# A change to a kernel

A Trainium2 kernel in raw Bass. Each change is traced through the code before it is run; then its result is given, and at the end why.

## The inputs

The reference program's inputs, by name, type and shape:

~~~text
x: float32 [16, 256, 256]
ctx_512: float32 [16, 256, 128]
L0_attn_Wq: float32 [256, 256]
L0_attn_Wk: float32 [256, 256]
L0_attn_Wv: float32 [256, 256]
L0_attn_lambda_params: float32 [4]
L0_attn_g1: float32 [256]
L0_attn_g2: float32 [16]
L0_attn_g3: float32 [256]
L0_attn_W1: float32 [256, 256]
L0_attn_W2: float32 [256, 256]
L0_xattn_Wq: float32 [256, 256]
L0_xattn_bq: float32 [256]
L0_xattn_Wk: float32 [128, 256]
L0_xattn_bk: float32 [256]
L0_xattn_Wv: float32 [128, 256]
L0_xattn_bv: float32 [256]
L0_ffn_wi: float32 [1024, 256]
L0_ffn_bi: float32 [1024]
L0_ffn_wo: float32 [256, 1024]
L0_ffn_bo: float32 [256]
L0_ffn_lora_A: float32 [8, 16, 256]
L0_ffn_lora_B: float32 [8, 1024, 16]
L0_ffn_gate_w: float32 [8, 256]
L0_ffn_gate_b: float32 [8]
~~~

## The kernel

This version passes the check below. Parts that the changes do not touch are left out, as marked.

~~~python
from contextlib import ExitStack
import numpy as np
import concourse.bass as bass
from concourse import mybir
F32 = mybir.dt.float32
F32R = mybir.dt.float32r
BF16 = mybir.dt.bfloat16
ALU = mybir.AluOpType
ACT = mybir.ActivationFunctionType
AX_X = mybir.AxisListType.X
P = 128
UNITS = 16
T = 256
TT = T // P
SU = UNITS // 2
ST = 2 * TT
SW = ST * P
D = 256
KD = D // P
H, HD = 16, 16
# ... lines 21 to 23 left out
SETS = 2
PG = P // (TG * SETS)
ROUNDS = 2
GR = PG // ROUNDS
# ... lines 28 to 30 left out
FT = FF // P
# ... lines 32 to 37 left out
class Unit:
    def __init__(self, pair, offset, least):
        self.pair, self.offset = pair, offset
        self.index = 2 * pair + offset
        self.slot = offset % 2
        self.turn = pair + offset // 2
        self.least = least
    def has(self, back):
        return self.least >= back
    def before(self, back):
        return Unit(self.pair, self.offset - back, self.least - back)
def nth(u, per_unit, k, loops=0):
    return u.index * per_unit + (k + loops * UNITS * per_unit)
def landed(u, dmas=1, loops=0):
    return u.turn * (16 * dmas) + 16 * dmas + loops * SLOT_FULL * dmas
def over_units(eng, units, stages):
    last = max(lag for lag, _ in stages)
    deepest = 4 if last <= 2 else 6
    assert last + 2 <= deepest and units % 2 == 0
    def step(t, pair=None):
        for lag, emit in stages:
            if pair is not None:
                emit(Unit(pair, t - lag, deepest - lag))
            elif 0 <= t - lag < units:
                emit(Unit(0, t - lag, t - lag))
    for t in range(deepest):
        step(t)
    with eng.Fori(deepest // 2, units // 2) as pair:
        for t in range(2):
            step(t, pair)
    for t in range(units, units + last):
        step(t)
def decoder(nc, x, ctx_512, Wq, Wk, Wv, lam, g1, g2, g3, W1, W2,
            xWq, xbq, xWk, xbk, xWv, xbv, wi, bi, wo, bo, lora_A, lora_B, gate_w, gate_b, out):
    assert x.shape == (UNITS, T, D)
    with ExitStack() as ctx:
# ... lines 74 to 76 left out
        def sem(name):
            assert name not in names
            names.add(name)
            return ctx.enter_context(nc.semaphore(name))
        pairs = [ctx.enter_context(nc.psum_tensor(f"banks{i}", [P, 2, 512], F32)) for i in range(4)]
        bank = [pairs[i // 2][:, i % 2] for i in range(8)]
# ... lines 83 to 97 left out
        g2row = sb("g2row", [P, H, HD])
# ... lines 99 to 101 left out
        bic = sb("bic", [P, FT])
# ... lines 103 to 113 left out
        qk_d = nc.dram_tensor("qk_scratch", (SU, ST, 2 * KD, HD, H // 2, P), F32).ap()
        v_d = nc.dram_tensor("v_scratch", (SU, SETS * TG, D, ST * PG), F32).ap()
# ... lines 116 to 127 left out
        with ExitStack() as a:
# ... lines 129 to 143 left out
            g2raw = sb("g2raw", [P, H, HD], F32, a)
# ... lines 145 to 165 left out
        with ExitStack() as a:
            below("project", PROJECT, a)
            xin = sb("xin", [P, 2, ST, D], F32, a)
            p_st = sb("p_st", [P, 2, ST, 6], F32, a)
            p_mv = sb("p_mv", [P, 2, ST, 2], F32, a)
            p_ve = sb("p_ve", [P, 2, ST], F32, a)
            p_rs = sb("p_rs", [P, 2, ST], F32, a)
            p_xn = sb("p_xn", [P, 2, ST, D], F32, a)
            p_xT = [pair(f"p_xT{i}", [P, KD, SW], a) for i in range(2)]
            p_exp = sb("p_exp", [P, 2, 512], F32, a)
            p_elu = sb("p_elu", [P, 2, 512], F32, a)
            p_qk = sb("p_qk", [P, 2, 2 * KD, SW], F32, a)
            p_v = sb("p_v", [P, 2, KD, SW], F32, a)
        p_in = [sem(f"p_in{i}") for i in range(2)]
        p_stats, p_var, p_ved, p_rstd = sem("p_stats"), sem("p_var"), sem("p_var_eps"), sem("p_rstd")
        p_norm, p_turned, p_hi, p_lo = sem("p_norm"), sem("p_turned"), sem("p_hi"), sem("p_lo")
        p_qkd, p_vd, p_negd, p_expd = sem("p_qkd"), sem("p_vd"), sem("p_negd"), sem("p_expd")
        p_elud, p_fin, p_vcopy = sem("p_elud"), sem("p_fin"), sem("p_vcopy")
        p_stored = [sem(f"p_stored{i}") for i in range(2)]
        s_mask = sem("masks_made")
        with ExitStack() as a:
            h_qk = sb("h_qk", [P, 2, 2 * H, P], F32, a)
            h_v = sb("h_v", [P, 2, HD, ST * PG], F32, a)
            h_sm = sb("h_sm", [P, ROUNDS, ST, 512], F32, a)
            h_wT = sb("h_wT", [P, 2, H, P], F32, a)
            h_wn = sb("h_wn", [P, 2, ST, D], F32, a)
        h_qkin = [sem(f"h_qkin{i}") for i in range(2)]
        h_vin = [sem(f"h_vin{i}") for i in range(2)]
        h_zeroed = sem("h_zeroed")
        h_sd, h_smd, h_ed, h_wTd, h_td, h_wnd = (sem(n) for n in ("h_scores", "h_masked", "h_values", "h_wT", "h_turned", "h_wn"))
        with ExitStack() as a:
            below("mix", MIX, a)
            m_w = sb("m_w", [P, 2, TT, D], F32, a)
            m_x = sb("m_x", [P, 2, TT, D], F32, a)
            m_sq = sb("m_sq", [P, TT, D], F32, a)
            m_ss = sb("m_ss", [P, TT * H], F32, a)
            m_ms = sb("m_ms", [P, 2, TT * H], F32, a)
            m_rh = sb("m_rh", [P, 2, TT * H], F32, a)
            m_n1 = sb("m_n1", [P, TT, D], F32, a)
            m_at = sb("m_at", [P, TT, D], F32, a)
            m_s3 = sb("m_s3", [P, TT], F32, a)
            m_m3 = sb("m_m3", [P, TT], F32, a)
            m_r3 = sb("m_r3", [P, TT], F32, a)
            m_t3 = sb("m_t3", [P, TT, D], F32, a)
            m_a2 = sb("m_a2", [P, 2, TT, D], F32, a)
# ... lines 211 to 215 left out
            brow = sb("brow", [P, D], F32, a)
# ... lines 217 to 224 left out
        with ExitStack() as a:
            borow = sb("borow", [P, D], F32, a)
            nbic = sb("nbic", [P, FT], F32, a)
# ... lines 228 to 276 left out
            f_xb = sb("f_xb", [P, 2, TT, D], F32, a)
            f_hT = pair("f_hT", [P, FT, T], a)
        c_xin = [sem(f"c_xin{i}") for i in range(2)]
        c_cin = [sem(f"c_cin{i}") for i in range(2)]
        c_stats, c_var, c_ved, c_rstd, c_nmrd, c_norm = (sem(n) for n in ("c_stats", "c_var", "c_var_eps", "c_rstd", "c_mean_rstd", "c_norm"))
        c_turned, c_hi, c_lo = sem("c_turned"), sem("c_hi"), sem("c_lo")
        c_xbd, c_rrd, c_rd = sem("c_xbd"), sem("c_rrd"), sem("c_rd")
        c_cturned, c_chi, c_clo = sem("c_cturned"), sem("c_chi"), sem("c_clo")
        c_cnhi, c_cnlo = sem("c_cnhi"), sem("c_cnlo")
        c_u, c_uhi, c_ulo = sem("c_u"), sem("c_uhi"), sem("c_ulo")
        c_s, c_mxd, c_mrd, c_nbd, c_pd, c_invd = sem("c_s"), sem("c_mxd"), sem("c_mrd"), sem("c_nbd"), sem("c_pd"), sem("c_invd")
        c_pturned, c_phi, c_plo = sem("c_pturned"), sem("c_phi"), sem("c_plo")
        c_o, c_ohi, c_olo = sem("c_o"), sem("c_ohi"), sem("c_olo")
        c_f, c_yd = sem("c_f"), sem("c_yd")
        f_stats, f_var, f_ved, f_rstd, f_nmrd, f_norm = (sem(n) for n in ("f_stats", "f_var", "f_var_eps", "f_rstd", "f_mean_rstd", "f_norm"))
        f_turned, f_hi, f_lo = sem("f_turned"), sem("f_hi"), sem("f_lo")
        f_la, f_lTd, f_ad_, f_lturned = sem("f_la"), sem("f_lTd"), sem("f_acopied"), sem("f_lturned")
        f_top1, f_exd, f_vsd, f_md = sem("f_top1"), sem("f_exd"), sem("f_vsd"), sem("f_md")
        f_mT, f_adm, f_adhi, f_adlo = sem("f_mT"), sem("f_adm"), sem("f_adhi"), sem("f_adlo")
        f_xbd, s_nbic = sem("f_xbd"), sem("bias_negated")
        s_bwide, s_brow, s_browd, s_borow = sem("bias_spread"), sem("bias_product"), sem("bias_row"), sem("out_bias")
        f_base, f_more, f_fed = sem("f_base"), sem("f_more"), sem("f_fed")
        f_h1d, f_hsd, f_hhi, f_hlo = sem("f_h1d"), sem("f_hsd"), sem("f_hhi"), sem("f_hlo")
        f_yd = sem("f_yd")
        def blocks(key, rows, k):
            return [nat[key][:, m, k * P:(k + 1) * P] for m in rows]
        jobs = []
        for k in range(KD):
            jobs.append((blocks("q", (0, 1), k) + blocks("k", (0, 1), k), wqkvT, ("heads", k), k))
        for k in range(KD):
            jobs.append((blocks("v", (0, 1), k), wqkvT, (k, 512, 768), k))
        for key, dst in (("w1", w1T), ("w2", w2T)):
            jobs.append((blocks(key, (0, 1), 0) + blocks(key, (0, 1), 1), dst, None, None))
        EARLY = len(jobs)
        QKV = 2 * KD
        for k in range(KD):
            for half in range(2):
                jobs.append((blocks("wi", range(4 * half, 4 * half + 4), k), wiT, (k, 512 * half, 512 * half + 512), None))
        for j in range(0, FT, 2):
# ... lines 316 to 321 left out
        def target(part, at):
            if at is None:
                return part[:, :, :].rearrange("p a b -> p (a b)")
            if at[0] == "heads":
                return part[:, at[1], 0:512].rearrange("p (c e h) -> p c h e", c=4, e=HD)
            if at[0] == "rows":
                return part[:, at[1]:at[1] + 2, :].rearrange("p a b -> p (a b)")
            if at[0] == "flat":
                return part[:, at[1]:at[1] + 512]
            return part[:, at[0], at[1]:at[2]]
        def from_bank(b, blks, at):
            turned = b[:, 0:len(blks) * P]
            if at is not None and at[0] == "heads":
                return turned.rearrange("p (c h e) -> p c h e", c=4, e=HD)
            return turned
        N_QKV, N_EARLY, N_SMALL, N_LATE, N_ROWS = 3, 5, 4, 4, 4
        f_chain = sem("f_chain")
        s_passed = sem("waits_passed")
        def apart(eng):
# ... lines 341 to 355 stand in the diff
            def first_two(load):
                for n in range(2):
                    load(Unit(0, n, n))
            def but_first_two(load):
                return lambda u: None if isinstance(u.index, int) and u.index < 2 else load(u)
            def with_last(emit, units=UNITS):
                return lambda u: emit() if isinstance(u.index, int) and u.index == units - 1 else None
            def load_x(u):
                if u.has(2):
                    sp.wait_ge(p_norm, nth(u, 1, -1))
                    apart(sp)
                sp.dma_start(xin[:, u.slot], x_s[u.index]).then_inc(p_in[u.slot], 16)
            loads = [(nat[k], w.rearrange("(m p) f -> p m f", p=P)) for k, w in
                     (("q", Wq), ("k", Wk), ("v", Wv), ("w1", W1), ("w2", W2), ("xq", xWq), ("xk", xWk), ("xv", xWv))]
            sp.dma_start(g1c[:, :], g1.rearrange("(k p) -> p k", p=P), allow_slow_non_contiguous=True).then_inc(s_w["g1"], 16)
            for n, (dst, src) in enumerate(loads):
# ... lines 372 to 380 left out
            small = [
                     (lamt[:, :], lam.rearrange("(a n) -> a n", a=1).broadcast_to([P, 4])),
                     (g2raw[:, 0, :], g2.rearrange("(a n) -> a n", a=1).broadcast_to([P, HD])),
# ... lines 384 to 389 left out
            rows = [
                     (g3row[:, :], g3.rearrange("(a n) -> a n", a=1).broadcast_to([P, D])),
                     (bvrow[:, :], xbv.rearrange("(a n) -> a n", a=1).broadcast_to([P, D])),
                     (gbrow[:, :], gate_b.rearrange("(a n) -> a n", a=1).broadcast_to([P, EX])),
                     (bic[:, :], bi.rearrange("(k p) -> p k", p=P))]
            for dst, src in rows:
                sp.dma_start(dst, src, allow_slow_non_contiguous=True).then_inc(s_w["rows"], 16)
            assert (len(loads), len(small), len(late)) == (N_QKV + N_EARLY, N_SMALL, N_LATE)
            assert len(rows) == N_ROWS
            def store_qkv(u):
                for c in range(2 * KD):
                    sp.wait_ge(p_fin, nth(u, 4, c + 1))
                    sp.dma_start(qk_d[u.index, :, c].rearrange("i e h t -> (e h) i t"),
                                 p_qk[:, u.slot, c].rearrange("p (i t) -> p i t", i=ST)).then_inc(p_stored[u.slot], 16)
                for b in range(KD):
# ... lines 405 to 420 stand in the diff
                for v in range(2):
                    if u.has(1):
                        sp.wait_ge(stored[v], nth(u, 16, 0))
                        apart(sp)
                    sp.dma_start(w_s[u.index, v], h_wn[:, u.slot, TT * v:TT * v + TT]).then_inc(stored[v], 16)
            def heads_of(n):
                def emit(u):
                    if not isinstance(u.index, int) or u.index != (1, SU - 1)[n]:
                        return
                    if n == 0:
                        sp.wait_ge(s_foldlo, 3)
                        sp.wait_ge(s_wlo, len(jobs))
                    load_qk(Unit(0, n, n))
                    load_v(Unit(0, n, n))
                return emit
            over_units(sp, SU, [(0, but_first_two(load_x)), (1, heads_of(1)), (2, store_qkv), (2, heads_of(0))])
            def load_w(u):
                if u.has(2):
                    sp.wait_ge(m_n1d, nth(u, 1, -1))
                    apart(sp)
                sp.wait_ge(stored[u.slot], landed(u))
                apart(sp)
                sp.dma_start(m_w[:, u.slot], tiles(w_d)[u.index]).then_inc(m_win[u.slot], 16)
            def start_mix():
                first_two(load_w)
            over_units(sp, SU, [(0, but_first_two(load_qk)), (0, but_first_two(load_v)), (2, with_last(start_mix, SU)), (4, store_w)])
            def load_mx(u):
                if u.has(2):
                    sp.wait_ge(m_xad, nth(u, 1, -1))
                apart(sp)
                sp.dma_start(m_x[:, u.slot], x_t[u.index]).then_inc(m_xin[u.slot], 16)
            def store_x1(u):
                sp.wait_ge(m_yd, nth(u, 1, 1))
                apart(sp)
                sp.dma_start(x1_t[u.index], m_y[:, u.slot]).then_inc(stored[u.slot], 16)
            def load_x1(u):
                if u.has(2):
                    sp.wait_ge(c_yd, nth(u, 2, -2))
                    apart(sp)
                sp.wait_ge(stored[u.slot], landed(u, 1, 1))
                apart(sp)
                sp.dma_start(c_x[:, u.slot], x1_t[u.index]).then_inc(c_xin[u.slot], 16)
            def load_context(u):
                if u.has(2):
                    sp.wait_ge(c_cnlo, nth(u, 1, -1))
                    apart(sp)
                    sp.wait_ge(c_cturned, nth(u, 1, -1))
                apart(sp)
                sp.dma_start(c_c[:, u.slot], ctx_t[u.index]).then_inc(c_cin[u.slot], 16)
# ... lines 470 to 473 left out
            over_units(sp, UNITS, [(0, but_first_two(load_w)), (2, load_mx), (2, with_last(start_tail)), (4, store_x1)])
            def store_out(u):
                sp.wait_ge(f_yd, nth(u, 2, 2))
                apart(sp)
                sp.dma_start(out_t[u.index], f_xb[:, u.slot]).then_inc(stored[u.slot], 16)
            over_units(sp, UNITS, [(0, but_first_two(load_x1)), (0, but_first_two(load_context)), (4, store_out)])
# ... lines 480 to 487 left out
        def _(pe):
# ... lines 489 to 525 left out
            def turn(dst, tile):
# ... lines 527 to 531 left out
            def turn_x(u):
# ... lines 533 to 535 left out
                for k in range(KD):
                    for i in range(ST):
# ... lines 538 to 550 left out
                                      lambda p: xT[p][:, k, :], k == 0, k == KD - 1)
                    ins.then_inc(p_qkd, 1)
                return emit
            def project_v(b):
                def emit(u):
                    if u.has(1):
                        pe.wait_ge(p_vcopy, nth(u, 2, b - 1))
                    xT = p_xT[u.slot]
                    for k in range(KD):
                        ins = product(pe, bank[6 + b][:, :], lambda p: wqkvT[p][:, k, 512 + b * P:512 + (b + 1) * P],
                                      lambda p: xT[p][:, k, :], k == 0, k == KD - 1)
                    ins.then_inc(p_vd, 1)
                return emit
            over_units(pe, SU, [(2, project(0)), (2, project(1)), (1, turn_x), (2, project(2)), (2, project(3)), (2, project_v(0)), (2, project_v(1))])
            pe.wait_ge(p_elud, 4 * SU)
            pe.wait_ge(p_vcopy, 2 * SU)
            def head_scores(r):
                def emit(u):
                    if r == 0:
                        pe.wait_ge(h_qkin[u.slot], landed(u, 2 * KD))
                    if r or u.has(1):
                        pe.wait_ge(h_smd, nth(u, 2 * ROUNDS, 2 * r))
                    for g in range(GR):
                        for c in range(SETS):
                            at = PG * c + GR * r + g
                            for i in range(ST):
                                rows = slice(32 * i, 32 * i + HD)
                                by_group = h_qk[rows, u.slot].rearrange("p (b h) (t g) -> p b g (h t)", b=2, t=TG)
                                ins = pe.matmul(bank[i][HT * c:HT * c + HT, g * HT:(g + 1) * HT],
                                                by_group[:, 1, at], by_group[:, 0, at], start=True, stop=True)
                    ins.then_inc(h_sd, 1)
                return emit
            def head_values(r):
                def emit(u):
                    if r == 0:
                        pe.wait_ge(h_vin[u.slot], landed(u, SETS))
                        if not u.has(1):
                            pe.wait_ge(h_zeroed, 1)
                    pe.wait_ge(h_smd, nth(u, 2 * ROUNDS, 2 * (r + 1)))
                    if r or u.has(1):
                        pe.wait_ge(h_wTd, nth(u, SETS * ROUNDS, SETS * r))
                    for g in range(GR):
                        for c in range(SETS):
                            for i in range(ST):
                                ins = pe.matmul(bank[4 + c][32 * i:32 * i + HD, g * HT:(g + 1) * HT],
# ... lines 596 to 600 left out
            def head_turn(q):
                def emit(u):
                    if q == 0:
                        pe.wait_ge(h_wTd, nth(u, SETS * ROUNDS, SETS * ROUNDS))
# ... lines 605 to 610 left out
            over_units(pe, SU, [(1, head_scores(0)), (2, head_values(1)), (3, head_turn(2)), (3, head_turn(3)),
                                (1, head_scores(1)), (1, head_values(0)), (2, head_turn(0)), (2, head_turn(1))])
            pe.wait_ge(h_wnd, 4 * SU)
# ... lines 614 to 619 left out
            ins.then_inc(s_brow, 1)
            def turn_attn(u):
# ... lines 622 to 624 left out
                turn(bank[u.slot], m_a2[:, u.slot]).then_inc(m_turned, 1)
# ... lines 626 to 645 left out
            over_units(pe, UNITS, [(4, hidden), (3, turn_attn), (4, mixed)])
            pe.wait_ge(m_yd, UNITS)
            def turn_cx(u):
                pe.wait_ge(c_norm, nth(u, 1, 1))
                pe.wait_ge(c_clo, nth(u, 1, 1))
                turn(bank[3], c_xn).then_inc(c_turned, 1)
            def turn_context(u):
                pe.wait_ge(c_cin[u.slot], landed(u))
# ... lines 654 to 674 left out
            def turn_p(u):
                pe.wait_ge(c_pd, nth(u, 2, 2))
                turn(bank[0], c_p).then_inc(c_pturned, 1)
# ... lines 678 to 692 left out
            def turn_f(u):
# ... lines 694 to 696 left out
                turn(bank[2], f_xn).then_inc(f_turned, 1)
# ... lines 698 to 721 left out
            def first(j):
                def emit(u):
# ... lines 724 to 726 left out
                    elif u.has(1):
# ... lines 728 to 764 left out
            over_units(pe, UNITS, [(4, fed(1)), (1, scores), (3, first(1)), (3, first(2)), (0, turn_context), (2, turn_f),
# ... lines 766 to 770 left out
        def _(act):
            act.wait_ge(s_w["g1"], 16)
            def high_parts(first, last):
                for n in range(first, last):
                    blks, dst, at, k = jobs[n]
                    act.wait_ge(s_turn, n + 1)
                    act.activation(target(dst[0], at), from_bank(bank[(n + 2) % 4], blks, at), ACT.Copy,
# ... lines 778 to 780 left out
            act.activation(flat(xqT[:, :, :]), bank[4][:, :], ACT.Copy).then_inc(s_foldc, 1)
            act.activation(flat(xkT[:, :, :]), bank[5][:, 0:2 * C], ACT.Copy).then_inc(s_foldc, 1)
# ... lines 783 to 786 left out
            act.activation(flat(mT[0][:, :, :]), bank[6][:, 0:2 * C], ACT.Copy).then_inc(s_folde, 1)
            act.activation(wbkrow[:, :], bank[7][:, 0:D], ACT.Copy).then_inc(s_folde, 1)
            act.activation(bqbk[:, :], bank[7][:, D:D + 1], ACT.Copy).then_inc(s_folde, 1)
            act.activation(bqk[:, :], bank[7][:, D + 8:D + 9], ACT.Copy).then_inc(s_folde, 1)
            act.activation(xwv[0][:, :], nat["xv"][:, 0, :], ACT.Copy).then_inc(s_folde, 1)
            high_parts(len(jobs) - 2, len(jobs))
            def p_split(u):
                if u.has(2):
                    act.wait_ge(p_vd, nth(u, 2, -2))
                for k in range(KD):
                    act.wait_ge(p_turned, nth(u, KD, k + 1))
                    act.activation(p_xT[u.slot][0][:, k, :], bank[k][:, :], ACT.Copy).then_inc(p_hi, 1)
            def p_exps(c):
                def emit(u):
                    act.wait_ge(p_qkd, nth(u, 4, c + 1))
                    if c >= 2 or u.has(1):
                        act.wait_ge(p_elud, nth(u, 4, c - 1))
                    act.activation(p_exp[:, c % 2], bank[2 + c][:, :], ACT.Relu, scale=-1.0).then_inc(p_negd, 1)
                    act.wait_ge(p_negd, nth(u, 4, c + 1))
                    act.activation(p_exp[:, c % 2], p_exp[:, c % 2], ACT.Exp, scale=-1.0).then_inc(p_expd, 1)
                return emit
            def p_values(b):
                def emit(u):
                    act.wait_ge(p_vd, nth(u, 2, b + 1))
                    if b == 0 and u.has(2):
                        act.wait_ge(p_stored[u.slot], u.turn * 96)
                    for c in range(SETS):
                        ins = act.activation(
                            p_v[:, u.slot, b, HT * TG * c:HT * TG * (c + 1)].rearrange("p (t i g) -> p t i g", t=TG, i=ST),
                            bank[6 + b][:, :].rearrange("p (i t s g) -> p s t i g", i=ST, t=TG, s=SETS)[:, c], ACT.Copy)
# ... lines 817 to 826 stand in the diff
                    if r == 0 and u.has(2):
                        act.wait_ge(h_td, nth(u, 4, -4))
                    to = h_wT[:, u.slot].rearrange("p h (t g) -> p (h t) g", t=TG)
                    for c in range(SETS):
                        act.activation(to[:, :, PG * c + GR * r:PG * c + GR * r + GR],
                                       bank[4 + c][:, :].rearrange("p (g x) -> p x g", g=GR), ACT.Copy).then_inc(h_wTd, 1)
                return emit
            def head_natural(q):
                def emit(u):
                    act.wait_ge(h_td, nth(u, 4, q + 1))
                    if q == 0 and u.has(2):
                        for v in range(2):
                            act.wait_ge(stored[v], nth(u, 16, -16))
                    to = h_wn[:, u.slot, :, 4 * q * HD:4 * (q + 1) * HD]
# ... lines 841 to 850 stand in the diff
                    act.wait_ge(m_ssd, nth(u, 1, 0))
                act.activation(flat(m_sq[:, :, :]), flat(m_w[:, u.slot]), ACT.Square).then_inc(m_sqd, 1)
            def m_squares3(u):
                act.wait_ge(m_atd, nth(u, 1, 1))
                if u.has(1):
                    act.wait_ge(m_m3d, nth(u, 1, 0))
                    act.wait_ge(m_t3d, nth(u, 2, 0))
                for i in range(TT):
                    act.activation(m_t3[:, i], m_at[:, i], ACT.Square, accum_out=m_s3[:, i:i + 1]).then_inc(m_s3d, 1)
            def m_split(u):
                act.wait_ge(m_turned, nth(u, 1, 1))
                if u.has(2):
                    act.wait_ge(m_h, nth(u, 1, -1))
                act.activation(flat(m_aT[u.slot][0][:, :, :]), bank[u.slot][:, :], ACT.Copy).then_inc(m_hi, 1)
            def m_gelus(u):
                act.wait_ge(m_h, nth(u, 1, 1))
# ... lines 867 to 872 left out
                act.activation(flat(m_hT[u.slot][0][:, :, :]), m_g[:, :], ACT.Copy).then_inc(m_ghi, 1)
            over_units(act, UNITS, [(4, m_gelus), (3, m_split), (2, m_squares3), (0, m_squares)])
# ... lines 875 to 884 left out
            def c_context(u):
# ... lines 886 to 888 left out
                act.activation(c_cT[0][:, :], bank[3][:, 0:T], ACT.Copy).then_inc(c_chi, 1)
# ... lines 890 to 894 left out
            def c_split(u):
# ... lines 896 to 898 left out
                act.activation(flat(c_xT[0][:, :, :]), bank[3][:, :], ACT.Copy).then_inc(c_hi, 1)
# ... lines 900 to 907 left out
            def c_psplit(u):
# ... lines 909 to 911 left out
                act.activation(flat(c_pT[0][:, :, :]), bank[0][:, :], ACT.Copy).then_inc(c_phi, 1)
            def c_osplit(u):
# ... lines 914 to 916 left out
                act.activation(c_oT[0][:, :], bank[2][:, 0:T], ACT.Copy).then_inc(c_ohi, 1)
# ... lines 918 to 921 left out
            def f_split(u):
# ... lines 923 to 925 left out
                act.activation(flat(f_xT[u.slot][0][:, :, :]), bank[2][:, :], ACT.Copy).then_inc(f_hi, 1)
            def f_adapters(u):
# ... lines 928 to 931 left out
                act.activation(f_lT[:, :], bank[1][:, 0:T], ACT.Copy).then_inc(f_lTd, 1)
                act.activation(f_a[:, :], bank[1][:, T:2 * T], ACT.Copy).then_inc(f_ad_, 1)
# ... lines 934 to 938 left out
            def f_adhigh(u):
# ... lines 940 to 942 left out
                act.activation(flat(f_adT[u.slot][0][:, :, :]), flat(f_ad[:, :, :]), ACT.Copy).then_inc(f_adhi, 1)
            HB = (6, 5, 4, 5)
            def relu(j):
                def emit(u):
                    act.wait_ge(f_base, nth(u, 4, j + 1))
                    if j >= 2 or u.has(1):
                        act.wait_ge(f_hsd, nth(u, 4, j - 1))
                    for c in range(2):
                        f = 2 * j + c
                        ins = act.activation(f_h1[:, j % 2, c * T:(c + 1) * T], bank[HB[j]][:, c * T:(c + 1) * T],
                                             ACT.Relu, bias=bic[:, f:f + 1])
                    ins.then_inc(f_h1d, 1)
                return emit
            def high(j):
                def emit(u):
                    act.wait_ge(f_hsd, nth(u, 4, j + 1))
                    if u.has(1):
                        act.wait_ge(f_fed, nth(u, 4, j - 3))
                    elif j == 0:
# ... lines 962 to 967 stand in the diff
                                    (1, c_exps), (2, f_split), (0, c_context), (3, relu(0)), (3, relu(1)), (1, c_psplit),
                                    (0, c_normalise), (2, f_adapters)])
        @block.vector
        def _(dve):
            dve.memset(mhalf[:, :], -0.5)
            dve.memset(nat["gw"][:, 0, :], 0.0).then_inc(s_gclear, 1)
            dve.memset(onesw[:, :], 1.0).then_inc(s_small, 1)
            dve.wait_ge(s_const, 1)
            dve.tensor_reduce(tokmask[:, :], identf[:, :].rearrange("p (j t) -> p t j", t=TG), AX_X, ALU.add).then_inc(s_mask, 1)
            dve.tensor_reduce(elow[:, :], identf[:, 0:P // 2], AX_X, ALU.add).then_inc(s_mask, 1)
            dve.wait_ge(s_mask, 2)
            dve.tensor_copy(blockmask[:, :].rearrange("p (n t) -> p n t", t=TG),
                            tokmask[:, :].rearrange("p (o t) -> p o t", o=1).broadcast_to([P, 512 // TG, TG]))
            dve.tensor_scalar(ehigh[:, :], elow[:, :], -1.0, 1.0, ALU.mult, ALU.add).then_inc(s_mask, 1)
            def low_parts(first, last):
                for n in range(first, last):
# ... lines 984 to 988 left out
                    else:
                        lo = target(dst[1], at)
                        parts = [(lo, turned, hi)] if at[0] != "heads" else [(lo[:, c], turned[:, c], hi[:, c]) for c in range(4)]
                        for to, src, high in parts:
                            ins = dve.scalar_tensor_tensor(out=to, in0=src, scalar=g1c[:, k:k + 1], in1=high,
                                                           op0=ALU.mult, op1=ALU.subtract)
# ... lines 995 to 997 left out
            dve.tensor_tensor(lprod[:, :], lamt[:, 0:4:2], lamt[:, 1:4:2], ALU.mult).then_inc(s_lam, 1)
            dve.wait_ge(s_small, 1)
            for k in range(2):
                ins = dve.tensor_scalar(bkwide[:, k, :], onesw[:, :], bkc[:, k:k + 1], None, ALU.mult)
            ins.then_inc(s_small, 1)
            dve.tensor_scalar(g2row[:, :, :], g2raw[:, 0:1, :].broadcast_to([P, H, HD]), 1.0 - LAMBDA_INIT, None, ALU.mult)
            def moments(u, stats, src, st, mv, done):
# ... lines 1005 to 1008 left out
                apart(dve)
# ... lines 1010 to 1015 left out
            def p_moments(u):
                dve.wait_ge(p_in[u.slot], landed(u))
                for i in range(ST):
# ... lines 1019 to 1021 left out
                apart(dve)
                for i in range(ST):
                    ins = dve.bn_aggr(p_mv[:, u.slot, i, :], p_st[:, u.slot, i, :])
                ins.then_inc(p_var, 1)
            def p_normalise(u):
# ... lines 1027 to 1029 left out
                for i in range(ST):
                    ins = dve.tensor_scalar(p_xn[:, u.slot, i, :], xin[:, u.slot, i, :], p_mv[:, u.slot, i, 0:1],
                                            p_rs[:, u.slot, i:i + 1], ALU.subtract, ALU.mult)
# ... lines 1033 to 1046 left out
            def prepare_rest(u):
                if not isinstance(u.index, int) or u.index:
# ... lines 1049 to 1052 left out
                dve.tensor_scalar(qfac[:, :], ldiff[:, :], LAMBDA_INIT, HEAD_SCALE, ALU.subtract, ALU.mult).then_inc(s_mask, 1)
                dve.wait_ge(s_mask, 4)
                dve.tensor_tensor(ehigh[:, :], ehigh[:, :], qfac[:, :], ALU.mult).then_inc(s_mask, 1)
                dve.wait_ge(s_mask, 5)
                dve.scalar_tensor_tensor(out=headfac[:, :], in0=elow[:, :], scalar=HEAD_SCALE, in1=ehigh[:, :],
                                         op0=ALU.mult, op1=ALU.add).then_inc(s_foldlo, 1)
# ... lines 1059 to 1063 left out
            over_units(dve, SU, [(1, p_moments), (1, p_normalise), (1, prepare_rest), (2, p_elus(0)), (2, p_elus(1)),
                                 (1, p_low), (2, p_elus(2)), (2, p_elus(3))])
            dve.wait_ge(p_elud, 4 * SU)
# ... lines 1067 to 1069 left out
            def head_masked(r):
                def emit(u):
                    dve.wait_ge(h_sd, nth(u, ROUNDS, r + 1))
                    if u.has(1):
                        dve.wait_ge(h_ed, nth(u, ROUNDS, r + 1 - ROUNDS))
                    for s in range(2):
                        dve.tensor_tensor(h_sm[:, r, 2 * s:2 * s + 2], pairs[s][:, :, :],
                                          blockmask[:, :].rearrange("p (o n) -> p o n", o=1).broadcast_to([P, 2, 512]),
                                          ALU.mult).then_inc(h_smd, 1)
                return emit
            over_units(dve, SU, [(1, head_masked(r)) for r in range(ROUNDS)])
            for i in range(2):
                dve.wait_ge(p_stored[i], 96 * (SU // 2))
            spread = m_y[:, :, :, :].rearrange("p a i (b n) -> p (a i b) n", n=P)
            dve.wait_ge(s_w["rows"], 16 * N_ROWS)
            for f in range(FT):
                ins = dve.tensor_scalar(spread[:, f, :], identf[:, :], 0.0, bic[:, f:f + 1], ALU.mult, ALU.add)
            ins.then_inc(s_bwide, 1)
            def m_sums(u):
# ... lines 1089 to 1091 left out
                dve.tensor_reduce(m_ss[:, :], m_sq[:, :, :].rearrange("p i (h e) -> p (i h) e", e=HD),
                                  AX_X, ALU.add).then_inc(m_ssd, 1)
            def m_heads(u):
                dve.wait_ge(m_rhd, nth(u, 1, 1))
                wide = m_rh[:, u.slot].rearrange("p (n o) -> p n o", o=1).broadcast_to([P, TT * H, HD])
                dve.tensor_tensor(m_n1[:, :, :].rearrange("p i (h e) -> p (i h) e", e=HD),
                                  m_w[:, u.slot].rearrange("p i (h e) -> p (i h) e", e=HD), wide, ALU.mult).then_inc(m_n1d, 1)
# ... lines 1099 to 1101 left out
                for i in range(TT):
                    ins = dve.tensor_tensor(m_at[:, i], m_n1[:, i], g2row[:, :, :].rearrange("p h e -> p (h e)"), ALU.mult)
                ins.then_inc(m_atd, 1)
            def m_third(u):
                dve.wait_ge(m_r3d, nth(u, 1, 1))
                dve.wait_ge(m_s3d, nth(u, 2, 2))
                for i in range(TT):
                    ins = dve.scalar_tensor_tensor(out=m_t3[:, i], in0=m_at[:, i], scalar=m_r3[:, i:i + 1],
                                                   in1=g3row[:, :], op0=ALU.mult, op1=ALU.mult)
# ... lines 1111 to 1116 left out
            def m_with_x(u):
                dve.wait_ge(m_xin[u.slot], landed(u))
# ... lines 1119 to 1128 left out
            def m_residual(u):
                dve.wait_ge(m_o, nth(u, 1, 1))
                dve.wait_ge(m_xad, nth(u, 1, 1))
                if u.has(2):
                    dve.wait_ge(stored[u.slot], u.turn * 16 + 1 * SLOT_FULL)
                dve.tensor_tensor(flat(m_y[:, u.slot]), bank[4 + u.slot][:, :], flat(m_xa[:, u.slot]), ALU.add).then_inc(m_yd, 1)
            dve.wait_ge(s_w["rows"], 16 * N_ROWS)
            over_units(dve, UNITS, [(3, m_third), (3, m_sum), (2, m_heads), (4, m_gsplit), (3, m_low), (3, m_with_x),
                                    (4, m_residual), (0, m_sums)])
            def c_moments(u):
                dve.wait_ge(c_xin[u.slot], landed(u))
# ... lines 1140 to 1175 left out
            def c_residual(u):
# ... lines 1177 to 1179 left out
                if u.has(2):
                    dve.wait_ge(f_xbd, nth(u, 1, -1))
                    dve.wait_ge(f_norm, nth(u, 1, -1))
                for i in range(TT):
                    dve.scalar_tensor_tensor(out=c_y[:, u.slot, i], in0=bank[0][:, i * D:(i + 1) * D],
                                             scalar=c_inv[:, i:i + 1], in1=c_x[:, u.slot, i],
                                             op0=ALU.mult, op1=ALU.add).then_inc(c_yd, 1)
# ... lines 1187 to 1197 left out
                ins.then_inc(chain["sem"], 1)
                dve.wait_ge(chain["sem"], nth(u, LINKS, chain["n"]))
# ... lines 1200 to 1208 left out
            def f_rank(u):
# ... lines 1210 to 1212 left out
                ins = dve.tensor_tensor(f_sc[:, :, :], f_ex[:, :, :],
                                        f_iv[:, :].rearrange("p (i o) -> p i o", o=1).broadcast_to([P, TT, EX]), ALU.mult)
# ... lines 1215 to 1220 left out
                link(u, dve.tensor_tensor(equal, equal, tril[:, :, :].rearrange("p (o e) j -> p o (e j)", o=1)
                                          .broadcast_to([P, TT, EX * EX]), ALU.mult))
# ... lines 1223 to 1233 left out
            def f_gate(u):
                link(u, dve.scalar_tensor_tensor(out=flat(f_top[:, :, :]), in0=flat(f_rk[:, :, :]), scalar=1.5,
                                                 in1=flat(f_sc[:, :, :]), op0=ALU.is_lt, op1=ALU.mult))
# ... lines 1237 to 1241 left out
                if u.has(2):
                    dve.wait_ge(stored[u.slot], u.turn * 16 + 2 * SLOT_FULL)
                for i in range(TT):
                    ins = dve.scalar_tensor_tensor(out=f_xb[:, u.slot, i], in0=borow[:, :], scalar=f_vs[:, u.slot, i:i + 1],
                                                   in1=c_y[:, u.slot, i], op0=ALU.mult, op1=ALU.add)
                ins.then_inc(f_xbd, 1)
            def f_masked(u):
# ... lines 1249 to 1253 left out
                for m in range(2):
                    dve.tensor_tensor(f_ad[:, m], f_a[:, :], bank[2][:, m * T:(m + 1) * T], ALU.mult).then_inc(f_adm, 1)
# ... lines 1256 to 1262 left out
            def total(j):
                def emit(u):
# ... lines 1265 to 1268 left out
                    for c in range(2):
                        f = 2 * j + c
                        ins = dve.scalar_tensor_tensor(out=f_hs[:, j % 2, c * T:(c + 1) * T], in0=bank[HB[j]][:, c * T:(c + 1) * T],
                                                       scalar=nbic[:, f:f + 1], in1=f_h1[:, j % 2, c * T:(c + 1) * T],
                                                       op0=ALU.max, op1=ALU.add)
                    ins.then_inc(f_hsd, 1)
                return emit
            def f_residual(u):
                dve.wait_ge(f_fed, nth(u, 4, 4))
                dve.wait_ge(f_xbd, nth(u, 1, 1))
                for i in range(TT):
                    dve.scalar_tensor_tensor(out=f_xb[:, u.slot, i], in0=bank[7][:, i * D:(i + 1) * D],
                                             scalar=f_vs[:, u.slot, i:i + 1], in1=f_xb[:, u.slot, i],
                                             op0=ALU.mult, op1=ALU.add).then_inc(f_yd, 1)
            dve.wait_ge(s_w["rows"], 16 * (N_ROWS + 1))
            dve.wait_ge(s_browd, 1)
            dve.scalar_tensor_tensor(out=borow[:, :], in0=borow[:, :], scalar=2.0, in1=brow[:, :],
                                     op0=ALU.mult, op1=ALU.add).then_inc(s_borow, 1)
            dve.wait_ge(s_borow, 1)
            dve.tensor_scalar(nbic[:, :], bic[:, :], -1.0, None, ALU.mult).then_inc(s_nbic, 1)
            dve.wait_ge(s_nbic, 1)
            over_units(dve, UNITS, [(2, f_moments), (4, total(2)), (1, c_usplit), (4, total(3)), (1, c_constant), (3, f_masked),
                                    (1, c_max), (3, f_adlow), (0, c_moments), (2, f_low), (3, f_gate), (0, c_clow), (1, c_plow),
                                    (3, total(0)), (3, total(1)), (1, c_olow), (2, f_shift), (0, c_low), (1, c_residual),
                                    (2, f_rank), (4, f_residual)])
        @block.gpsimd
        def _(pool):
            pool.memset(identf[:, :], 0.0).then_inc(s_cleared, 1)
            pool.memset(tril[:, :, :], 1.0).then_inc(s_cleared, 1)
            pool.wait_ge(s_cleared, 2)
            pool.affine_select(out=identf[:, :], in_=identf[:, :], compare_op=ALU.not_equal, fill=1.0, base=0,
                               pattern=[[-1, P]], channel_multiplier=1).then_inc(s_const, 1)
            pool.affine_select(out=tril[:, :, :], in_=tril[:, :, :], compare_op=ALU.is_gt, fill=0.0, base=0,
                               pattern=[[1, EX], [-1, EX]], channel_multiplier=0)
            pool.wait_ge(s_const, 1)
            pool.tensor_copy(identb[:, :], identf[:, :])
            def rstd(u, step_sem, ready, src, scale, add, tmp, out_ap, width, done, loops=0):
                pool.wait_ge(*ready)
                apart(pool)
                pool.tensor_scalar(tmp, src, scale, add, ALU.mult, ALU.add).then_inc(step_sem, 1)
                pool.wait_ge(step_sem, nth(u, 1, 1, loops))
                pool.tensor_tensor(out_ap, tmp, mhalf[:, 0:width], ALU.pow).then_inc(done, 1)
            def p_rstds(u):
                if u.has(2):
                    pool.wait_ge(p_norm, nth(u, 1, -1))
                rstd(u, p_ved, (p_var, nth(u, 1, 1)), p_mv[:, u.slot, :, 1], 1.0 + RMS_EPS, RMS_EPS * LN_EPS,
                     p_ve[:, u.slot], p_rs[:, u.slot], ST, p_rstd)
            def p_final(c):
                def emit(u):
# ... lines 1318 to 1320 left out
                    if c == 0 and u.has(2):
                        pool.wait_ge(p_stored[u.slot], u.turn * 96)
                    apart(pool)
                    pool.tensor_scalar(p_qk[:, u.slot, c], p_elu[:, c % 2], -1.0, headfac[:, 0:1] if c < KD else 1.0,
                                       ALU.add, ALU.mult).then_inc(p_fin, 1)
                return emit
            over_units(pool, SU, [(1, p_rstds), (2, p_final(0)), (2, p_final(1)), (2, p_final(2)), (2, p_final(3))])
            def m_rheads(u):
                if u.has(2):
                    pool.wait_ge(m_n1d, nth(u, 1, -1))
                rstd(u, m_msd, (m_ssd, nth(u, 1, 1)), m_ss[:, :], 1.0 / HD, RMS_EPS, m_ms[:, u.slot], m_rh[:, u.slot], TT * H, m_rhd)
# ... lines 1332 to 1335 left out
            over_units(pool, UNITS, [(1, m_rheads), (2, m_rthird)])
            def scales(u, step_sem, var, mv, tmp, rs, nm, rstd_done, mean_done):
                rstd(u, step_sem, (var, nth(u, 1, 1)), mv[:, :, 1], 1.0, LN_EPS, tmp, rs, TT, rstd_done)
                pool.wait_ge(rstd_done, nth(u, 1, 1))
                apart(pool)
                for i in range(TT):
                    ins = pool.tensor_scalar(nm[:, i:i + 1], mv[:, i, 0:1], rs[:, i:i + 1], -1.0, ALU.mult, ALU.mult)
# ... lines 1343 to 1347 left out
            def c_constant(u):
# ... lines 1349 to 1351 left out
                pool.tensor_tensor(c_rr[:, :, :], c_xn[:, :, :],
                                   wbkrow[:, :].rearrange("p (o n) -> p o n", o=1).broadcast_to([P, TT, D]), ALU.mult).then_inc(c_rrd, 1)
            def c_natural(u):
                pool.wait_ge(c_cin[u.slot], landed(u))
# ... lines 1356 to 1358 left out
                apart(pool)
                pool.tensor_scalar(hi, flat(c_c[:, u.slot]), 1.0, 0.0, ALU.mult, ALU.add).then_inc(c_cnhi, 1)
# ... lines 1361 to 1371 left out
            def remainder(j):
                def emit(u):
# ... lines 1374 to 1376 left out
                    elif j == 0:
# ... lines 1378 to 1382 left out
            over_units(pool, UNITS, [(4, remainder(3)), (0, c_rstds), (0, c_natural), (3, remainder(0)), (0, c_with_bias),
# ... lines 1384 to 1403 left out
~~~

## The check

Each version is built for the chip and then run in the instruction-level simulator with its race detector on. The run must end, and the outputs must be finite and agree with the reference within bounds. A version can fail by a data race, a semaphore race, a deadlock, NaN or inf, wrong values, a read of memory that it has not written, or a refusal by the build. The simulator fills memory that was never written with NaN and refuses most reads of bytes that still belong to an earlier tile.

## Change 1, to the kernel above

~~~diff
--- before.py
+++ after.py
@@ -341,15 +341,6 @@
             eng.sem_inc(s_passed, 1)
         def flat(ap):
             return ap.rearrange("p a b -> p (a b)")
-        def q_k_tiles(eng, u, which):
-            if u.has(2):
-                eng.wait_ge(h_sd, nth(u, ROUNDS, -ROUNDS))
-                apart(eng)
-            eng.wait_ge(p_stored[u.slot], landed(u, 6))
-            apart(eng)
-            for i in which:
-                eng.dma_start(h_qk[32 * i:32 * i + HD, u.slot].rearrange("x (c h) t -> x c (h t)", c=2 * KD),
-                              qk_d[u.index, i].rearrange("c e h t -> e c (h t)")).then_inc(h_qkin[u.slot], 16)
         block = ctx.enter_context(nc.Block())
         @block.sync
         def _(sp):
@@ -405,16 +396,36 @@
                     sp.wait_ge(p_vcopy, nth(u, 2, b + 1))
                     sp.dma_start(v_d[u.index][:, b * P:(b + 1) * P].rearrange("x p n -> p x n"),
                                  p_v[:, u.slot, b].rearrange("p (x n) -> p x n", x=SETS * TG)).then_inc(p_stored[u.slot], 16)
+            def in_flight(u, n, most):
+                past = n - most
+                if past >= ST:
+                    sp.wait_ge(h_vin[u.slot], u.turn * 16 * SETS + 16 * (past - ST + 1))
+                    apart(sp)
+                elif past >= 0:
+                    sp.wait_ge(h_qkin[u.slot], u.turn * 16 * ST + 16 * (past + 1))
+                    apart(sp)
+            MOST = 2
             def load_qk(u):
-                q_k_tiles(sp, u, range(ST) if isinstance(u.index, int) and u.index < 2 else range(ST // 2))
+                if u.has(2):
+                    sp.wait_ge(h_sd, nth(u, ROUNDS, -ROUNDS))
+                    apart(sp)
+                sp.wait_ge(p_stored[u.slot], landed(u, 6))
+                apart(sp)
+                for i in range(ST):
+                    in_flight(u, i, MOST)
+                    sp.dma_start(h_qk[32 * i:32 * i + HD, u.slot].rearrange("x (c h) t -> x c (h t)", c=2 * KD),
+                                 qk_d[u.index, i].rearrange("c e h t -> e c (h t)")).then_inc(h_qkin[u.slot], 16)
             def load_v(u):
                 if u.has(2):
                     sp.wait_ge(h_ed, nth(u, ROUNDS, -ROUNDS))
-                apart(sp)
+                    apart(sp)
                 for c in range(SETS):
+                    in_flight(u, ST + c, MOST)
                     sp.dma_start(h_v[HT * c:HT * c + HT, u.slot].rearrange("p e n -> p (e n)"),
                                  v_d[u.index, TG * c:TG * c + TG].rearrange("t (h e) n -> h t (e n)", e=HD)
                                  ).then_inc(h_vin[u.slot], 16)
+                for n in range(MOST):
+                    in_flight(u, ST + SETS + n, MOST)
             def store_w(u):
                 sp.wait_ge(h_wnd, nth(u, 4, 4))
                 apart(sp)
@@ -817,10 +828,6 @@
                     ins.then_inc(p_vcopy, 1)
                 return emit
             over_units(act, SU, [(2, p_exps(0)), (2, p_exps(1)), (1, p_split), (2, p_exps(2)), (2, p_exps(3)), (2, p_values(0)), (2, p_values(1))])
-            def load_q_k(u):
-                if isinstance(u.index, int) and u.index < 2:
-                    return
-                q_k_tiles(act, u, range(ST // 2, ST))
             def head_rows(r):
                 def emit(u):
                     act.wait_ge(h_ed, nth(u, ROUNDS, r + 1))
@@ -841,10 +848,8 @@
                     turned = bank[6 + q % 2][:, :].rearrange("p (h i c) -> p i h c", h=4, i=ST)
                     act.activation(to.rearrange("p i (h e) -> p i h e", e=HD), turned[:, :, :, 0:HD], ACT.Copy).then_inc(h_wnd, 1)
                 return emit
-            over_units(act, SU, [(2, head_rows(1)), (0, load_q_k), (3, head_natural(2)), (3, head_natural(3)),
+            over_units(act, SU, [(2, head_rows(1)), (3, head_natural(2)), (3, head_natural(3)),
                                  (1, head_rows(0)), (2, head_natural(0)), (2, head_natural(1))])
-            act.wait_ge(s_brow, 1)
-            act.activation(brow[:, :], bank[7][:, 0:D], ACT.Copy).then_inc(s_browd, 1)
             def m_squares(u):
                 act.wait_ge(m_win[u.slot], landed(u))
                 if u.has(1):
@@ -962,6 +967,8 @@
                         act.wait_ge(m_yd, UNITS)
                     act.activation(flat(f_hT[0][:, 2 * j:2 * j + 2, :]), f_hs[:, j % 2], ACT.Copy).then_inc(f_hhi, 1)
                 return emit
+            act.wait_ge(s_brow, 1)
+            act.activation(brow[:, :], bank[7][:, 0:D], ACT.Copy).then_inc(s_browd, 1)
             act.wait_ge(s_w["rows"], 16 * N_ROWS)
             over_units(act, UNITS, [(2, c_osplit), (4, high(0)), (1, c_split), (3, f_exps), (4, relu(2)), (1, c_queries),
                                     (4, high(1)), (4, relu(3)), (4, high(2)), (2, f_normalise), (3, f_adhigh), (4, high(3)),
~~~

### Trace

1. Hunks in order.
(a) `q_k_tiles` goes; it was shared by two queues and touched `h_qk`, `qk_d`, `h_qkin`, and the waits on `h_sd` and `p_stored`.
(b) In the sync block, `in_flight` and `MOST = 2` are new. `load_qk` issues all ST tiles, `load_v` waits between its tiles and drains at its end, and its `apart(sp)` moves under `u.has(2)`. Touched: `h_qk`, `h_v`, `h_qkin[2]`, `h_vin[2]`.
(c) On the scalar engine, `load_q_k` goes.
(d) Its entry in the scalar `over_units` goes, and the `brow` copy (wait on `s_brow`, read of `bank[7][:, 0:D]`, increment of `s_browd`) leaves its place before the mix.
(e) The same two lines reappear after the mix, before the last scalar loop.

2. Totals on the load semaphores. T=256, P=128, so TT=2, ST=4, KD=2, SU=8, SETS=2. Each unit puts 4 transfers of 16 on `h_qkin[u.slot]`, 64 in all, and 2 on `h_vin[u.slot]`, 32 in all. `head_scores` waits `landed(u, 2 * KD)` = turn*64+64, and `head_values` waits `landed(u, SETS)` = turn*32+32. Both are full totals and both still hold after the move to one queue.

3. `in_flight` by hand for unit 0 (slot 0, turn 0).
n=0 and n=1: past is -2 and -1, so no wait, and transfers 0 and 1 are issued, both with `.then_inc(h_qkin[u.slot], 16)`.
n=2: past=0, `sp.wait_ge(h_qkin[u.slot], u.turn * 16 * ST + 16 * (past + 1))` is a wait for 16; then transfer 2.
n=3: past=1, a wait for 32; then transfer 3.
`load_v`: n=4 gives past=2, a wait for 48; then V transfer 0. n=5 gives past=3, a wait for 64; then V transfer 1.
Drain: n=6 gives past=4, `h_vin` at 16; n=7 gives past=5, `h_vin` at 32.
The thresholds can all be reached, so the queue does not stop for ever on them.

4. Which increment meets the wait for 16 at n=2? Transfers 0 and 1 are both outstanding on the one semaphore, and nothing was waited on between them. Issue order on the queue does not decide it: the Trainium skill's DMA page says completion is not FIFO per issuing engine. It also says that two transfers in flight on one semaphore can fill each other's count, and asks for one semaphore per in-flight slot. So 16 can come from transfer 0, from transfer 1, or from a mixture of their per-engine +1 increments. The wait does not identify the transfer it means to retire.
The wait for 32 has the same trouble with transfers 0, 1 and 2 as candidates, since the first wait proved none of them finished; so has 48. Only 64 names a full set.

5. Does the same occur on `h_vin`? At the first drain wait, V transfers 0 and 1 have both been issued and the threshold is 16. Either can meet it. The following wait for 32 is a full total and is sound.

6. Middle trip, unit 4 (slot 0, turn 2). Base 2*64=128. `h_sd` is waited on first, and unit 2's drain already proved 128. Transfers 0 and 1 go out, then a wait for 144 with both pending: the ambiguity returns. Last trip, unit 7 (slot 1, turn 3): base 192, first wait 208, the same.

7. Does the printed code elsewhere wait on a partial count with several transfers pending? `store_qkv` issues 6 on `p_stored[u.slot]`, but readers wait for `landed(u, 6)` = turn*96+96 or for turn*96, which are whole sets. `store_w` issues one transfer per `stored[v]` and, before the next, waits `sp.wait_ge(stored[v], nth(u, 16, 0))`, so one is pending at a time; `load_w` may then wait on the count of one tile. The new partial waits have no such line between their transfers.

8. Does data go wrong through it? No consumer relies on a partial wait: `head_scores` and `head_values` use full totals, and destinations are disjoint (partitions 32*i to 32*i+15, or HT*c onward). The fault is one of semaphore ordering, not of `h_qk` contents.

9. The moved `apart(sp)`. For units 0 and 1, `load_v` no longer calls it before its loop, but at n=4 `in_flight` waits and calls `apart(sp)` before the first V transfer. The scratch `v_d` is ordered by `sp.wait_ge(p_stored[u.slot], landed(u, 6))` in the preceding `load_qk`, which covers the V stores among its 6.

10. Early loads for a cycle. `heads_of(0)` fires at index 1, after `store_qkv` of unit 1, and loads unit 0; its stores were issued earlier on the same queue, so `p_stored[0]` reaches 96. `heads_of(1)` fires at index 7 with lag 1 and loads unit 1, whose stores are likewise behind it. The new waits depend on transfers already issued. No cycle.

11. The scalar queue without `load_q_k`. Its waits on `h_sd` and `p_stored` went with it, and the same waits now stand in `load_qk` on the queue that issues the transfers. Nothing printed on the scalar engine needed them.

12. The `brow` move. The tensor engine increments `s_brow` before its mix, so the later scalar wait is met. The vector engine waits `s_browd` before `borow`, after its own mix, and the scalar mix does not need `borow`: no cycle.
Could `bank[7]` be overwritten first? Printed mix uses are `bank[u.slot]` for `turn_attn` and `m_split` and `bank[4 + u.slot]` for `m_residual`; the bank of `hidden` is left out. In the last phase `bank[7]` feeds `f_residual`; the products come from `f_hT`, whose high part follows the moved copy in scalar order, though the body of `fed` is left out. No conflict is shown.

13. Weighing. The `brow` move rests partly on unseen lines and shows no fault. The partial waits in `in_flight` show one on the printed lines, first at unit 0, n=2: two pending transfers, one semaphore, a threshold that either can meet. It does not depend on a rare schedule, as the two transfers are issued with nothing between them. The forecast is a report of a semaphore race on `h_qkin`. The remaining chance of a pass is that same-queue transfers are treated as completing in order.

Verdict before the run: it fails with a semaphore race (chance of passing: 12 in 100).

### Result

The version failed with a semaphore race.

~~~text
SemaphoreRace: SP (I-121) waits for semaphore $143 h_qkin0 >= 16, which can be met by SP (I-118) (incremented it to 16) and also by SP (I-119) (incremented it to 32): on hardware the wait may pass after either.
~~~

## Trying a fix

Step 4 found this fault. The wait for `h_qkin0 >= 16` (I-121) is unit 0's at n=2, and I-118 and I-119 are transfers 0 and 1. Here each transfer that is pending at one of these partial waits gets its own semaphore. Step 5's `h_vin` wait has the same slip.

~~~diff
--- before.py
+++ after.py
@@ -399,9 +399,6 @@
             def in_flight(u, n, most):
                 past = n - most
-                if past >= ST:
-                    sp.wait_ge(h_vin[u.slot], u.turn * 16 * SETS + 16 * (past - ST + 1))
-                    apart(sp)
-                elif past >= 0:
-                    sp.wait_ge(h_qkin[u.slot], u.turn * 16 * ST + 16 * (past + 1))
+                if past >= 0:
+                    sp.wait_ge((h_qkin, h_vin)[past % 2][u.slot], u.turn * (8 * (ST + SETS)) + 16 * (past // 2 + 1))
                     apart(sp)
             MOST = 2
@@ -415,5 +412,5 @@
                     in_flight(u, i, MOST)
                     sp.dma_start(h_qk[32 * i:32 * i + HD, u.slot].rearrange("x (c h) t -> x c (h t)", c=2 * KD),
-                                 qk_d[u.index, i].rearrange("c e h t -> e c (h t)")).then_inc(h_qkin[u.slot], 16)
+                                 qk_d[u.index, i].rearrange("c e h t -> e c (h t)")).then_inc((h_qkin, h_vin)[i % 2][u.slot], 16)
             def load_v(u):
                 if u.has(2):
@@ -424,5 +421,5 @@
                     sp.dma_start(h_v[HT * c:HT * c + HT, u.slot].rearrange("p e n -> p (e n)"),
                                  v_d[u.index, TG * c:TG * c + TG].rearrange("t (h e) n -> h t (e n)", e=HD)
-                                 ).then_inc(h_vin[u.slot], 16)
+                                  ).then_inc((h_qkin, h_vin)[(ST + c) % 2][u.slot], 16)
                 for n in range(MOST):
                     in_flight(u, ST + SETS + n, MOST)
@@ -579,5 +576,6 @@
                 def emit(u):
                     if r == 0:
-                        pe.wait_ge(h_qkin[u.slot], landed(u, 2 * KD))
+                        for s in (h_qkin, h_vin):
+                            pe.wait_ge(s[u.slot], u.turn * (8 * (ST + SETS)) + 8 * ST)
                     if r or u.has(1):
                         pe.wait_ge(h_smd, nth(u, 2 * ROUNDS, 2 * r))
@@ -595,5 +593,6 @@
                 def emit(u):
                     if r == 0:
-                        pe.wait_ge(h_vin[u.slot], landed(u, SETS))
+                        for s in (h_qkin, h_vin):
+                            pe.wait_ge(s[u.slot], landed(u, (ST + SETS) // 2))
                         if not u.has(1):
                             pe.wait_ge(h_zeroed, 1)
~~~

Transfers alternate between the two existing semaphores, three on each per unit, so two stay in flight with one pending per semaphore. Scores wait for 32 past turn*48 on both, values for 48. Later increments follow the counted ones through the queue's own waits and drain. No semaphore is added. The risks are an unseen user of the old totals and the moved `brow` copy, whose bank and space rest partly on left-out lines. Chance of passing: 75 in 100.

The patched version passed the check.

The pass confirms that alternating `h_qkin` and `h_vin` by parity cures the race; the patched version was not run on a chip. It keeps two transfers in flight and adds no semaphore, but each name now counts both kinds of load. `past % 2` is tied to `MOST = 2`: with 3, transfers 0 and 2 could both meet the first wait, so a larger `MOST` needs more semaphores to choose from. The `brow` move passed only together with the rest.

## Why change 1 failed

The rule is that an increment which a wait does not count must be ordered after the wait, or after the increments that the wait counts. Transfer 1's increment is ordered after neither the wait for 16 nor transfer 0's increment. The message applies it, and the Trainium skill's DMA page supports it: completion is not FIFO per issuing engine, and each in-flight slot needs its own semaphore. Before the change, the printed waits on `h_qkin` and `h_vin` were for full totals only, `landed(u, 2 * KD)` and `landed(u, SETS)`.

On a chip only the limit on transfers in flight would be loose. By the code, `head_scores` and `head_values` wait for full totals and the destinations are disjoint, so no printed consumer would read stale data: only the checker objects, though no run on a chip shows it.

The trace in hindsight. The forecast was right. Steps 3 and 4 decided it. Step 6 is false in "unit 2's drain already proved 128": unit 2 has turn 1, and its wait for 64 + 64 = 128 on `h_qkin` comes at n = 5, before the second V transfer; the drain waits only on `h_vin`. The conclusion stands. Step 5's second fault, the drain's wait for 16 on `h_vin` with both V transfers pending, is gone from the patched version, where the drain waits for 48 past `u.turn * 48` on each semaphore with one transfer pending on it. Step 12 rested partly on left-out lines, as it said. The result settles step 13's doubt: for the wait for 16, the checker does not take the increments of these two transfers on one queue to land in order.

To carry over. When a change limits DMAs in flight by waiting for part of a semaphore's count, list every transfer that may still be pending on that semaphore. An increment that the wait does not count must be ordered after the wait or after the increments that it counts. Where one is not, give each in-flight slot its own semaphore, or wait for the full total of what has been issued.
